# First-layer attention: the row-maximum matmuls move two chunks further ahead of the scores, with the key blocks and PSUM bank rotation rescheduled to match

A Trainium2 kernel in raw Bass, reviewed for correctness before it was run.

## The reference

~~~python
import numpy as np
import jax
import jax.numpy as jnp
def _softmax(x, axis=-1):
    return jax.nn.softmax(x, axis=axis)
def _gelu(x):
    return jax.nn.gelu(x, approximate=True)
def _silu(x):
    return jax.nn.silu(x)
def _sigmoid(x):
    return jax.nn.sigmoid(x)
def _layernorm(x, axis=-1, eps=1e-05):
    m = jnp.mean(x, axis=axis, keepdims=True)
    v = jnp.var(x, axis=axis, keepdims=True)
    return (x - m) / jnp.sqrt(v + eps)
def _scatter_add(tgt, idx, src, axis=0):
    return tgt.at[idx].add(src)
def _segment_sum(src, seg, n):
    return jax.ops.segment_sum(src, seg, n)
kernel_name = 'mk_seq_preln_d2_jaxref_r8_ee3305'
def setup_inputs(seed: int=0):
    np.random.seed(seed)
    _w = jnp.asarray
    def _L0_attn_setup():
        import jax, jax.numpy as jnp
        import numpy as np
        import math
        D_MODEL, N_HEADS, D_K, D_C, D_HR = (128, 8, 128, 32, 32)
        B, S = (4, 256)
        key = jax.random.key(seed)
        ks = jax.random.split(key, 17)
        def lin(k, fan_in, fan_out):
            lim = 1.0 / math.sqrt(fan_in)
            kw, kb = jax.random.split(k)
            W = jax.random.uniform(kw, (fan_in, fan_out), jnp.float32, -lim, lim)
            b = jax.random.uniform(kb, (fan_out,), jnp.float32, -lim, lim)
            return (W, b)
        W_DQ, b_DQ = lin(ks[0], D_MODEL, D_C)
        W_UQ, b_UQ = lin(ks[1], D_C, N_HEADS * D_K)
        W_DKV, b_DKV = lin(ks[2], D_MODEL, D_C)
        W_UK, b_UK = lin(ks[3], D_C, N_HEADS * D_K)
        W_UV, b_UV = lin(ks[4], D_C, N_HEADS * D_K)
        W_QR, b_QR = lin(ks[5], D_C, N_HEADS * D_HR)
        W_KR, b_KR = lin(ks[6], D_MODEL, D_HR)
        W_O, b_O = lin(ks[7], N_HEADS * D_K, D_MODEL)
        h_t = jax.random.normal(ks[8], (B, S, D_MODEL), jnp.float32)
        return {'h_t': h_t, 'W_DQ': W_DQ, 'b_DQ': b_DQ, 'W_UQ': W_UQ, 'b_UQ': b_UQ, 'W_DKV': W_DKV, 'b_DKV': b_DKV, 'W_UK': W_UK, 'b_UK': b_UK, 'W_UV': W_UV, 'b_UV': b_UV, 'W_QR': W_QR, 'b_QR': b_QR, 'W_KR': W_KR, 'b_KR': b_KR, 'W_O': W_O, 'b_O': b_O}
    _L0_attn_in = _L0_attn_setup()
    def _L0_ffn_setup():
        import jax, jax.numpy as jnp
        import numpy as np
        TOP_K = 2
        key = jax.random.key(seed)
        ks = jax.random.split(key, 6)
        B, S, D, BN, E = (32, 256, 128, 64, 8)
        return {'x': jax.random.normal(ks[0], (B, S, D), dtype=jnp.float32), 'gate_w': jax.random.normal(ks[1], (E, D), dtype=jnp.float32) * 0.02, 'down_w': jax.random.normal(ks[2], (E, BN, D), dtype=jnp.float32) * 0.02, 'down_b': jax.random.normal(ks[3], (E, BN), dtype=jnp.float32) * 0.02, 'up_w': jax.random.normal(ks[4], (E, D, BN), dtype=jnp.float32) * 0.02, 'up_b': jax.random.normal(ks[5], (E, D), dtype=jnp.float32) * 0.02}
    _L0_ffn_in = _L0_ffn_setup()
    def _L1_attn_setup():
        import jax, jax.numpy as jnp
        import numpy as np
        HEADS = 16
        DIM_HEAD = 64
        ANCHORS = 64
        DIM = 128
        INNER = HEADS * DIM_HEAD
        SCALE = DIM_HEAD ** (-0.5)
        key = jax.random.key(seed)
        ks = jax.random.split(key, 5)
        b, n = (8, 512)
        x = jax.random.normal(ks[0], (b, n, DIM), dtype=jnp.float32)
        W_emb = jax.random.normal(ks[1], (2 * INNER, DIM), dtype=jnp.float32) * DIM ** (-0.5)
        W_anchor = jax.random.normal(ks[2], (ANCHORS, DIM_HEAD), dtype=jnp.float32) * DIM_HEAD ** (-0.5)
        W_out = jax.random.normal(ks[3], (DIM, INNER), dtype=jnp.float32) * INNER ** (-0.5)
        b_out = jnp.zeros((DIM,), dtype=jnp.float32)
        return {'x': x, 'W_emb': W_emb, 'W_anchor': W_anchor, 'W_out': W_out, 'b_out': b_out}
    _L1_attn_in = _L1_attn_setup()
    def _L1_ffn_setup():
        import jax, jax.numpy as jnp
        import numpy as np
        B, S, D, M, E, K = (2, 256, 128, 176, 8, 2)
        key = jax.random.key(seed)
        k0, k1, k2, k3, k4 = jax.random.split(key, 5)
        scale = 0.02
        return {'x': jax.random.normal(k0, (B, S, D), dtype=jnp.float32), 'w_gate': jax.random.normal(k1, (D, E), dtype=jnp.float32) * scale, 'w_g': jax.random.normal(k2, (E, D, M), dtype=jnp.float32) * scale, 'w_u': jax.random.normal(k3, (E, D, M), dtype=jnp.float32) * scale, 'w_d': jax.random.normal(k4, (E, M, D), dtype=jnp.float32) * scale}
    _L1_ffn_in = _L1_ffn_setup()
    _d = {'L0_attn_h_t': _L0_attn_in['h_t'], 'L0_attn_W_DQ': _L0_attn_in['W_DQ'], 'L0_attn_b_DQ': _L0_attn_in['b_DQ'], 'L0_attn_W_UQ': _L0_attn_in['W_UQ'], 'L0_attn_b_UQ': _L0_attn_in['b_UQ'], 'L0_attn_W_DKV': _L0_attn_in['W_DKV'], 'L0_attn_b_DKV': _L0_attn_in['b_DKV'], 'L0_attn_W_UK': _L0_attn_in['W_UK'], 'L0_attn_b_UK': _L0_attn_in['b_UK'], 'L0_attn_W_UV': _L0_attn_in['W_UV'], 'L0_attn_b_UV': _L0_attn_in['b_UV'], 'L0_attn_W_QR': _L0_attn_in['W_QR'], 'L0_attn_b_QR': _L0_attn_in['b_QR'], 'L0_attn_W_KR': _L0_attn_in['W_KR'], 'L0_attn_b_KR': _L0_attn_in['b_KR'], 'L0_attn_W_O': _L0_attn_in['W_O'], 'L0_attn_b_O': _L0_attn_in['b_O'], 'L0_ffn_gate_w': _L0_ffn_in['gate_w'], 'L0_ffn_down_w': _L0_ffn_in['down_w'], 'L0_ffn_down_b': _L0_ffn_in['down_b'], 'L0_ffn_up_w': _L0_ffn_in['up_w'], 'L0_ffn_up_b': _L0_ffn_in['up_b'], 'L1_attn_W_emb': _L1_attn_in['W_emb'], 'L1_attn_W_anchor': _L1_attn_in['W_anchor'], 'L1_attn_W_out': _L1_attn_in['W_out'], 'L1_attn_b_out': _L1_attn_in['b_out'], 'L1_ffn_w_gate': _L1_ffn_in['w_gate'], 'L1_ffn_w_g': _L1_ffn_in['w_g'], 'L1_ffn_w_u': _L1_ffn_in['w_u'], 'L1_ffn_w_d': _L1_ffn_in['w_d']}
    _x0 = _d['L0_attn_h_t']
    _d['L0_attn_h_t'] = jax.random.normal(jax.random.fold_in(jax.random.key(seed), 1), (1, 2048, 128), dtype=_x0.dtype)
    del _x0
    return _d
def reference(L0_attn_h_t, L0_attn_W_DQ, L0_attn_b_DQ, L0_attn_W_UQ, L0_attn_b_UQ, L0_attn_W_DKV, L0_attn_b_DKV, L0_attn_W_UK, L0_attn_b_UK, L0_attn_W_UV, L0_attn_b_UV, L0_attn_W_QR, L0_attn_b_QR, L0_attn_W_KR, L0_attn_b_KR, L0_attn_W_O, L0_attn_b_O, L0_ffn_gate_w, L0_ffn_down_w, L0_ffn_down_b, L0_ffn_up_w, L0_ffn_up_b, L1_attn_W_emb, L1_attn_W_anchor, L1_attn_W_out, L1_attn_b_out, L1_ffn_w_gate, L1_ffn_w_g, L1_ffn_w_u, L1_ffn_w_d):
    def _L0_attn_ref(h_t, W_DQ, b_DQ, W_UQ, b_UQ, W_DKV, b_DKV, W_UK, b_UK, W_UV, b_UV, W_QR, b_QR, W_KR, b_KR, W_O, b_O):
        import jax, jax.numpy as jnp
        import numpy as np
        import math
        D_MODEL, N_HEADS, D_K, D_C, D_HR = (128, 8, 128, 32, 32)
        B, S = (4, 256)
        b, s, _ = h_t.shape
        c_q = h_t @ W_DQ + b_DQ
        c_kv = h_t @ W_DKV + b_DKV
        q_c = (c_q @ W_UQ + b_UQ).reshape(b, s, N_HEADS, D_K).transpose(0, 2, 1, 3)
        k_c = (c_kv @ W_UK + b_UK).reshape(b, s, N_HEADS, D_K).transpose(0, 2, 1, 3)
        v_c = (c_kv @ W_UV + b_UV).reshape(b, s, N_HEADS, D_K).transpose(0, 2, 1, 3)
        q_r = (c_q @ W_QR + b_QR).reshape(b, s, N_HEADS, D_HR).transpose(0, 2, 1, 3)
        k_r = (h_t @ W_KR + b_KR)[:, None, :, :]
        k_r = jnp.broadcast_to(k_r, (b, N_HEADS, s, D_HR))
        q = jnp.concatenate([q_c, q_r], axis=-1)
        k = jnp.concatenate([k_c, k_r], axis=-1)
        scale = 1.0 / math.sqrt(D_K + D_HR)
        scores = jnp.einsum('bhsd,bhtd->bhst', q, k) * scale
        attn = jax.nn.softmax(scores, axis=-1)
        o = jnp.einsum('bhst,bhtd->bhsd', attn, v_c)
        o = o.transpose(0, 2, 1, 3).reshape(b, s, N_HEADS * D_K)
        return o @ W_O + b_O
    def _L0_ffn_ref(x, gate_w, down_w, down_b, up_w, up_b):
        import jax, jax.numpy as jnp
        import numpy as np
        TOP_K = 2
        pooled = x.mean(axis=1)
        gate = jax.nn.softmax(pooled @ gate_w.T, axis=-1)
        top_w, top_i = jax.lax.top_k(gate, TOP_K)
        top_w = top_w / (top_w.sum(axis=-1, keepdims=True) + 1e-08)
        Wd = down_w[top_i]
        bd = down_b[top_i]
        Wu = up_w[top_i]
        bu = up_b[top_i]
        h = jax.nn.gelu(jnp.einsum('bsd,bkcd->bksc', x, Wd) + bd[:, :, None, :], approximate=False)
        h = h * top_w[:, :, None, None]
        out = jnp.einsum('bksc,bkdc->bsd', h, Wu)
        out = out + (top_w[:, :, None] * bu).sum(axis=1)[:, None, :]
        return out
    def _L1_attn_ref(x, W_emb, W_anchor, W_out, b_out):
        import jax, jax.numpy as jnp
        import numpy as np
        HEADS = 16
        DIM_HEAD = 64
        ANCHORS = 64
        DIM = 128
        INNER = HEADS * DIM_HEAD
        SCALE = DIM_HEAD ** (-0.5)
        b, n, _ = x.shape
        emb = x @ W_emb.T
        qk, v = jnp.split(emb, 2, axis=-1)
        qk = qk.reshape(b, n, HEADS, DIM_HEAD).transpose(0, 2, 1, 3)
        v = v.reshape(b, n, HEADS, DIM_HEAD).transpose(0, 2, 1, 3)
        anchor_B = qk @ W_anchor.T * SCALE
        attn = jax.nn.softmax(anchor_B, axis=-1)
        s = jnp.sum(attn, axis=-2)
        recip = s ** (-1.0)
        recip = jnp.where(jnp.isinf(recip), 0.0, recip)
        out = jnp.einsum('bhna,bhnd->bhad', attn, v)
        out = recip[..., None] * out
        out = jnp.einsum('bhna,bhad->bhnd', attn, out)
        out = out.transpose(0, 2, 1, 3).reshape(b, n, INNER)
        return out @ W_out.T + b_out
    def _L1_ffn_ref(x, w_gate, w_g, w_u, w_d):
        import jax, jax.numpy as jnp
        import numpy as np
        B, S, D, M, E, K = (2, 256, 128, 176, 8, 2)
        scores = x @ w_gate
        topk_scores, topk_idx = jax.lax.top_k(scores, K)
        topk_probs = jax.nn.softmax(topk_scores, axis=-1)
        gating = jnp.sum(jax.nn.one_hot(topk_idx, E, dtype=topk_probs.dtype) * topk_probs[..., None], axis=-2)
        hidden = jax.nn.silu(jnp.einsum('bsd,edm->ebsm', x, w_g)) * jnp.einsum('bsd,edm->ebsm', x, w_u)
        expert_out = jnp.einsum('ebsm,emd->ebsd', hidden, w_d)
        y = jnp.einsum('bse,ebsd->bsd', gating, expert_out)
        return y
    x = L0_attn_h_t
    x = x + _L0_attn_ref(_layernorm(x, axis=-1), L0_attn_W_DQ, L0_attn_b_DQ, L0_attn_W_UQ, L0_attn_b_UQ, L0_attn_W_DKV, L0_attn_b_DKV, L0_attn_W_UK, L0_attn_b_UK, L0_attn_W_UV, L0_attn_b_UV, L0_attn_W_QR, L0_attn_b_QR, L0_attn_W_KR, L0_attn_b_KR, L0_attn_W_O, L0_attn_b_O)
    x = x + _L0_ffn_ref(_layernorm(x, axis=-1), L0_ffn_gate_w, L0_ffn_down_w, L0_ffn_down_b, L0_ffn_up_w, L0_ffn_up_b)
    x = x + _L1_attn_ref(_layernorm(x, axis=-1), L1_attn_W_emb, L1_attn_W_anchor, L1_attn_W_out, L1_attn_b_out)
    x = x + _L1_ffn_ref(_layernorm(x, axis=-1), L1_ffn_w_gate, L1_ffn_w_g, L1_ffn_w_u, L1_ffn_w_d)
    return x
_drawn_inputs = setup_inputs
def setup_inputs(seed=0):
    import zlib
    import numpy as np
    out = dict(_drawn_inputs(seed))
    spreads = {'L1_attn_b_out': (0.0, 0.1)}
    factors = {'L0_attn_W_DQ': 8.0,
     'L0_attn_b_DQ': 8.0,
     'L0_attn_W_UQ': 8.0,
     'L0_attn_b_UQ': 8.0,
     'L0_attn_W_DKV': 8.0,
     'L0_attn_b_DKV': 2.761,
     'L0_attn_W_UK': 8.0,
     'L0_attn_b_UK': 8.0,
     'L0_attn_W_QR': 8.0,
     'L0_attn_b_QR': 8.0,
     'L0_attn_W_KR': 8.0,
     'L0_attn_b_KR': 8.0,
     'L0_ffn_gate_w': 2.871,
     'L0_ffn_down_w': 4.33,
     'L0_ffn_down_b': 8.0,
     'L0_ffn_up_w': 4.204,
     'L0_ffn_up_b': 2.973,
     'L1_attn_W_anchor': 8.0,
     'L1_ffn_w_gate': 8.0,
     'L1_ffn_w_g': 8.0,
     'L1_ffn_w_u': 8.0,
     'L1_ffn_w_d': 8.0}
    for name, (base, spread) in spreads.items():
        noise = np.random.default_rng([zlib.crc32(name.encode()), seed]).standard_normal(out[name].shape)
        drawn = base * np.exp(spread * noise) if base else spread * noise
        out[name] = jnp.asarray(drawn.astype(out[name].dtype))
    for name, factor in factors.items():
        out[name] = (out[name] * factor).astype(out[name].dtype)
    return out
~~~

## The kernel before

This version passed the check below.

Parts that the change does not touch are left out, as marked.

~~~python
from contextlib import ExitStack
import concourse.bass as bass
from concourse import mybir
ALU = mybir.AluOpType
ACT = mybir.ActivationFunctionType
AX = mybir.AxisListType
F32 = mybir.dt.float32
F32R = mybir.dt.float32r
U32 = mybir.dt.uint32
P = 128
BLK = 512
TPB = BLK // P
EPS = 1e-5
def build_kernel(nc, d, out):
    S, D = d["L0_attn_h_t"].shape[1:]
    NT = S // P
    NB = S // BLK
    C = d["L0_attn_W_DQ"].shape[1]
    H = d["L0_attn_W_QR"].shape[1] // C
    DK = d["L0_attn_W_UQ"].shape[1] // H
    C1 = C + 1
    KW = 2 * C
    SCALE = float(DK + C) ** -0.5
    assert D == P and DK == P and NT == 16 and H == 8 and C == 32
    ctx = ExitStack()
    with ctx:
        def sb(name, shape, dt=F32):
            return ctx.enter_context(nc.sbuf_tensor(name, shape, dt))
        def sem(name):
            return ctx.enter_context(nc.semaphore(name))
        ps = ctx.enter_context(nc.psum_tensor("ps", [P, 8, BLK], F32))
        X = sb("X", [P, NT, D])
# ... lines 33 to 35 left out
        E = d["L0_ffn_gate_w"].shape[0]
        BN = d["L0_ffn_down_w"].shape[1]
        A = d["L1_attn_W_anchor"].shape[0]
        H1 = d["L1_attn_W_out"].shape[1] // A
        HP = H1 // 2
        M1 = d["L1_ffn_w_g"].shape[2]
        CH = E * M1 // P
        NS = NB * CH
        assert E == 8 and 2 * BN == P and 2 * A == P and E * M1 == CH * P
        gate0 = sb("gate0", [E, D])
        with nc.sbuf_tensor("prb2", [P, H1, A], F32) as prb2:
# ... lines 47 to 69 left out
        with nc.sbuf_tensor("gT", [P, S], F32R) as gT:
# ... lines 71 to 74 left out
        def sb(name, shape, dt=F32, stack=prep):
            return stack.enter_context(nc.sbuf_tensor(name, shape, dt))
# ... lines 77 to 93 left out
        def sb(name, shape, dt=F32):
            return ctx.enter_context(nc.sbuf_tensor(name, shape, dt))
# ... lines 96 to 119 left out
        def sb(name, shape, dt=F32, stack=attn):
            return stack.enter_context(nc.sbuf_tensor(name, shape, dt))
        SH, ONE0, ONE1 = 3 * C, 3 * C + 1, 3 * C + 3
        KBUF = 3
# ... lines 124 to 132 left out
        q_cols = sb("q_cols", [P, NB, BLK], F32R)
        val = sb("val", [P, NT, C])
        proj = sb("proj", [P, H, D])
        ones_v = sb("ones_v", [P, C])
        mean_v = sb("mean_v", [P, 1])
        nmx = sb("nmx", [P, 2, TPB], F32R)
        E_SH, E_ONE, M_KEY, M_CQ, M_KK, B_CQ, B_CQM = range(7)
        ld_x = [sem(f"ld_x{b}") for b in range(NB)]
        ld_k, ld_p, ld_u, ld_q, ld_w = sem("ld_k"), sem("ld_p"), sem("ld_u"), sem("ld_q"), sem("ld_w")
        N_LD_K, N_LD_P, N_LD_U, N_LD_Q, N_LD_W = 3, 7, 4, 4, 5
        N_ONES, N_CONST = 16, 18
        s_const, s_zero, s_unit = sem("s_const"), sem("s_zero"), sem("s_unit")
        s_st, s_mv, s_ve, s_rstd, s_hn = sem("s_st"), sem("s_mv"), sem("s_ve"), sem("s_rstd"), sem("s_hn")
        s_hT_ps, s_hT = sem("s_hT_ps"), sem("s_hT")
        s_wT_ps, s_wT, s_place = sem("s_wT_ps"), sem("s_wT"), sem("s_place")
        s_a_ps, s_wah, s_wal, s_kb_ps, s_kb = sem("s_a_ps"), sem("s_wah"), sem("s_wal"), sem("s_kb_ps"), sem("s_kb")
        s_bkm = sem("s_bkm")
        s_kk_ps, s_cq_ps, s_val_ps = sem("s_kk_ps"), sem("s_cq_ps"), sem("s_val_ps")
        s_kkh, s_cqh, s_kk, s_cq, s_val, s_qcol = (sem(n) for n in ("s_kkh", "s_cqh", "s_kk", "s_cq", "s_val", "s_qcol"))
        s_g_ps, s_g, s_b_ps, s_gb, s_gbias = sem("s_g_ps"), sem("s_g"), sem("s_b_ps"), sem("s_gb"), sem("s_gbias")
        RING = NT
        CPB = NT // 2
        NBLK = H * NB
        NCHUNK = NBLK * CPB
        NG = P // C
        NW = NT // (2 * NG)
        LEAD = CPB + 2
        KLEAD = NB
        U = 7
        A_BANK = (4, 2)
        KB_AT = H * C1
        prob = sb("prob", [P, RING, BLK])
        part = sb("part", [P, 2, NG, BLK])
        pair = sb("pair", [P, 2, BLK])
        den_sb = sb("den_sb", [P, BLK])
        den = sb("den", [P, 2, TPB])
        mx = sb("mx", [P, 2, TPB, 4])
        u_sb = sb("u_sb", [P, 2, BLK])
        rden = sb("rden", [P, 2, TPB])
        s_aside = sem("s_aside")
        s_kps, s_kh, s_key = sem("s_kps"), sem("s_kh"), sem("s_key")
        s_mps, s_mrd, s_sel = sem("s_mps"), sem("s_mrd"), sem("s_nmx")
        s_shift = sem("s_shift")
        s_sc, s_exp, s_pv, s_sum = sem("s_sc"), sem("s_exp"), sem("s_pv"), sem("s_sum")
        s_late, s_pair = sem("s_late"), sem("s_pair")
        def begun(n):
            return 4 if n == 0 else 5 * n + 4
        def paired(n):
            return 5 * n + 7
        s_join = sem("s_join")
        s_usb, s_ops, s_rden, s_acc = sem("s_usb"), sem("s_ops"), sem("s_rden"), sem("s_acc")
        s_ones, s_densb, s_dend = sem("s_ones"), sem("s_densb"), sem("s_dend")
        s_den_ps, DEN_PS0 = s_place, 1
        SUMS_AT, OUT_AT = 1, 6
        BANK, BEFORE, holds = {}, {}, {}
        def place_item(item, bank):
            BANK[item], BEFORE[item], holds[bank] = bank, holds.get(bank), item
        turn = 0
        for x in range(2 * LEAD):
            place_item(("rows", x), 3 + x % 4)
        for n in range(NBLK):
            todo = []
            for slot in range(CPB):
                lin = CPB * n + slot + LEAD
                if lin < NCHUNK:
                    todo += [("rows", 2 * lin), ("rows", 2 * lin + 1)]
                if slot == 0 and n + KLEAD < NBLK:
                    todo += [("keys", n + KLEAD)] + ([("queries", n + 2)] if n < 2 else [])
                if slot == 5 and n == 0:
                    todo += [("folded", 0), ("folded", 1)]
                if slot == SUMS_AT and 2 <= n < NBLK - 1:
                    todo.append(("sums", n - 2))
                if slot == OUT_AT and 2 <= n < NBLK - 1:
                    todo.append(("out", n - 2))
            for item in todo:
                place_item(item, 3 + turn % 4)
                turn += 1
        for item, bank in ((("sums", NBLK - 3), 4), (("out", NBLK - 3), 6), (("sums", NBLK - 2), 5), (("norm", 0), 3),
                           (("out", NBLK - 2), 5), (("sums", NBLK - 1), 6), (("norm", 1), 4), (("out", NBLK - 1), 5)):
            place_item(item, bank)
        attn.close()
        late = ctx.enter_context(ExitStack())
        def sb(name, shape, dt=F32):
            return late.enter_context(nc.sbuf_tensor(name, shape, dt))
        hT_hi = sb("hT_hi", [P, S], F32R)
        hT_lo = sb("hT_lo", [P, S], F32R)
        w_hi = [sb(f"w_hi{n}", [P, E * M1], F32R) for n in range(3)]
        with ExitStack() as over:
            w_lo = [over.enter_context(nc.sbuf_tensor(f"w_lo{n}", [P, E * M1], F32R)) for n in range(3)]
        w_raw = [sb(f"w_raw{n}", [P, E * M1]) for n in range(3)]
        cen = emb[:, :, :].rearrange("p (b t) d -> p b (t d)", b=2).rearrange("p b (h a) -> p b h a", a=A)
        prb_hT = hT[:, :, :].rearrange("p (b x) n -> p b (x n)", b=2).rearrange("p b (h a) -> p b h a", a=A)
        prb = [prb_hT[:, 0], prb_hT[:, 1], prb2[:, :, :]]
        nrm = [sb("nrm0", [P, H1, A]), hid0[:, :, :].rearrange("p x n -> p (x n)").rearrange("p (h a) -> p h a", a=A), nrm2]
        phalf = [t.rearrange("p (h a) -> p h a", a=A // 2)
# ... lines 228 to 239 left out
        gw = sb("gw", [P, NB, TPB, E])
        def layernorm(tag, wait_x, whole, by_scalar=NB, signals=None, first=0):
            names = ("st", "mv", "ve", "rstd", "hn", "ps", "hT", "lo") + (("nmr", "hns") if by_scalar < NB else ())
            s = signals or {n: sem(f"s_{tag}_{n}") for n in names}
            def normed(eng, b):
                if b < by_scalar:
                    eng.wait_ge(s["hn"], TPB * (first + b + 1))
                else:
                    eng.wait_ge(s["hns"], TPB * (b - by_scalar + 1))
            def on_vector_stats(dve, b):
# ... lines 250 to 252 left out
                if b >= 2:
                    dve.wait_ge(s["rstd"], first + b - 1)
                    if b - 2 >= by_scalar:
                        dve.wait_ge(s["nmr"], 2 * (b - 2 - by_scalar) + 1)
                for i in range(TPB):
                    dve.wait_ge(s["st"], TPB * (first + b) + i + 1)
                    dve.bn_aggr(mv[:, b % 2, i, :], stats[:, b % 2, i, :]).then_inc(s["mv"], 1)
            def on_gpsimd(pool, b):
                pool.wait_ge(s["mv"], TPB * (first + b + 1))
                if b >= 2:
                    normed(pool, b - 2)
                pool.tensor_scalar(vare[:, b % 2, :], mv[:, b % 2, :, 1], EPS, None, ALU.add).then_inc(s["ve"], 1)
                pool.wait_ge(s["ve"], first + b + 1)
                pool.tensor_tensor(rstd[:, b % 2, :], vare[:, b % 2, :], mhalf[:, :], ALU.pow).then_inc(s["rstd"], 1)
                if b >= by_scalar:
                    pool.tensor_scalar(nmr[:, b % 2, :], mv[:, b % 2, :, 0], -1.0, None, ALU.mult).then_inc(s["nmr"], 1)
                    pool.wait_ge(s["nmr"], 2 * (b - by_scalar) + 1)
                    pool.wait_ge(s["rstd"], first + b + 1)
                    pool.tensor_tensor(nmr[:, b % 2, :], nmr[:, b % 2, :], rstd[:, b % 2, :], ALU.mult).then_inc(s["nmr"], 1)
            def norm(eng, b):
                if b >= by_scalar:
                    eng.wait_ge(s["nmr"], 2 * (b - by_scalar + 1))
                else:
                    eng.wait_ge(s["rstd"], first + b + 1)
                for i in range(TPB):
                    t = TPB * b + i
                    if b >= by_scalar:
                        eng.activation(hn[:, t, :], X[:, t, :], ACT.Identity, bias=nmr[:, b % 2, i:i + 1],
                                       scale=rstd[:, b % 2, i:i + 1]).then_inc(s["hns"], 1)
                    else:
                        eng.tensor_scalar(hn[:, t, :], X[:, t, :], mv[:, b % 2, i, 0:1], rstd[:, b % 2, i:i + 1],
                                          ALU.subtract, ALU.mult).then_inc(s["hn"], 1)
# ... lines 285 to 289 left out
            def on_scalar(act, b, bank):
                act.wait_ge(s["ps"], first + b + 1)
                if whole:
                    act.activation(hT[:, b, :], ps[:, bank, :], ACT.Copy, accum_out=hsum[:, b:b + 1]).then_inc(s["hT"], 1)
                else:
                    act.copy(hT_hi[:, b * BLK:(b + 1) * BLK], ps[:, bank, :]).then_inc(s["hT"], 1)
            def on_vector_lo(dve, b, bank):
                cols = slice(b * BLK, (b + 1) * BLK)
                dve.wait_ge(s["hT"], first + b + 1)
                dve.tensor_tensor(hT_lo[:, cols], ps[:, bank, :], hT_hi[:, cols].bitcast(F32), ALU.subtract).then_inc(s["lo"], 1)
            return s, on_vector_stats, on_gpsimd, norm, on_tensor, on_scalar, on_vector_lo, normed
# ... lines 301 to 308 left out
        V_BANK = (1, 3, 2, 3)
        s_g1, s_whi, s_wlo, s_xo = sem("s_g1"), sem("s_whi"), sem("s_wlo"), sem("s_xo")
        TOP, EXPD, IDX, OH0, OH1, CW0, CW1 = range(7)
        AT_GATE, AT_LOGIT, AT_OH, AT_POOL, AT_GB, AT_BIAS = P, P + E, P + 2 * E, P + C, 2 * P, 3 * P
        AT_TW = D + E
        s_sc1, s_d1, s_e1, s_gt_ps, s_gt, s_gtl, s_z0 = (sem(n) for n in ("s_sc1", "s_d1", "s_e1", "s_gt_ps", "s_gt", "s_gtl", "s_z0"))
        fin = w_v[:, :, :].rearrange("p (x h) d -> p x (h d)", x=TPB)[:, 0:2, :]
        with nc.sbuf_tensor("pT", [P, HP, S], F32) as pT:
# ... lines 317 to 323 left out
        GB, GR, G_FIRST, G_LAST = 1, 6, 4, 3
        ROWS0 = GB * CH + G_FIRST
        gT_rows = sb("gT_rows", [E, (NB - GB) * BLK])
        g_rows = nc.dram_tensor("g_rows", [E, (NB - GB) * BLK], F32, kind="Internal").ap()
# ... lines 328 to 341 left out
        DLAG = 3
        GATE_STEPS, READ_SCORES, DIFF = 11, 2, 4
        NORM_BANK, SCORE_BANK, GATE_BANK = (4, 5, 4, 7), (6, 7, 6, 7), (0, 7, 7, 7)
        SCALE1 = float(A) ** -0.5
        LAG1 = 3
        FMAX = 3.4028234663852886e38
# ... lines 348 to 355 left out
        with nc.Block() as block:
# ... lines 357 to 444 left out
            def _(act):
# ... lines 446 to 478 left out
                def latents_hi(b, bank):
                    act.wait_ge(s_kk_ps, b + 1)
                    act.activation(kk[:, b * BLK:(b + 1) * BLK], ps[:, bank, :], ACT.Identity, bias=b_kk[:, 1:2],
                                   scale=unit[:, M_KK:M_KK + 1]).then_inc(s_kkh, 1)
                def queries_hi(b, bank):
                    act.wait_ge(s_cq_ps, b + 1)
                    act.activation(q_rows[:, b, :], ps[:, bank, :], ACT.Identity, bias=unit[:, B_CQM:B_CQM + 1],
# ... lines 486 to 489 left out
                def folded():
                    for m in range(2):
                        act.wait_ge(s_g_ps, m + 1)
                        act.copy(proj[:, 4 * m:4 * (m + 1), :], ps[:, BANK["folded", m], :].rearrange("p (h n) -> p h n", h=4)).then_inc(s_g, 1)
                def keys_hi(e, bank):
                    h, b = e // NB, e % NB
                    if e == 4 * NB:
# ... lines 497 to 506 left out
                def sums_out(n):
# ... lines 508 to 510 left out
                    if n < NBLK - 1:
                        act.copy(den_sb[:, 0:P], ps[:, BANK["sums", n], 0:P]).then_inc(s_densb, 1)
                    else:
                        act.copy(den_sb[:, :].rearrange("r (i p) -> r i p", i=TPB),
                                 ps[:, BANK["sums", n], :].rearrange("r (p i) -> r i p", i=TPB)).then_inc(s_densb, 1)
                def exponential(n, t):
                    g = NT * n + t
# ... lines 518 to 533 left out
                weights_T(0)
                weights_T(1)
                latents_hi(1, U)
                queries_hi(0, 3)
                rows_T(2)
                absorbed_hi(0)
                rows_T(3)
                act.wait_ge(s_kb, 2)
                keys_hi(0, 3)
                keys_hi(1, 5)
                weights_T(2)
                latents_hi(2, 0)
                latents_hi(3, 2)
                keys_hi(2, U)
                keys_hi(3, 0)
                act.wait_ge(s_b_ps, 2)
                act.copy(g_bias[:, :], ps[:, 1, 0:D]).then_inc(s_gbias, 1)
                absorbed_hi(1)
                queries_hi(1, 0)
                for n in range(NBLK):
                    for t in range(NT):
                        if t == 4 and n >= 1:
                            sums(n - 1)
                        if t == 2 * SUMS_AT + 2 and n >= 2:
                            sums_out(n - 2)
                        if t == 10 and n == NBLK - 1:
                            sums_out(n - 1)
                        if t == 2 and n + KLEAD < H * NB:
                            keys_hi(n + KLEAD, BANK["keys", n + KLEAD])
                            if n < 2:
                                queries_hi(n + 2, BANK["queries", n + 2])
                        if t == 12 and n == 0:
                            folded()
                        exponential(n, t)
                        if n == NBLK - 1 and t == 10:
                            ln0_act(act, 0, 3)
                ln0_act(act, 1, 4)
                sums_out(NBLK - 1)
                sums(NBLK - 1)
                act.wait_ge(s_an_ps, 1)
                act.wait_ge(s_aside, NB + 1)
                act.copy(anchors2[0:A, 0:A], ps[0:A, 0, 0:A]).then_inc(s_an, 1)
                act.copy(anchors2[A:P, A:P], ps[0:A, 0, 0:A]).then_inc(s_an, 1)
                act.activation(gate0T[:, :], ps[:, 0, AT_GATE:AT_GATE + E], ACT.Copy, scale=1.0 / S).then_inc(s_an, 1)
                act.wait_ge(s_up_ps, 1)
                act.copy(up_x[:, :, :], ps[:, 7, :].rearrange("p (j n) -> p j n", j=E // 2)).then_inc(s_upx, 1)
                ln0_act(act, 2, 3)
                def anchors_hi(m):
                    act.wait_ge(s_wa_ps, m + 1)
                    act.copy(w_a_hi[:, m * BLK:(m + 1) * BLK], ps[:, 7 - 2 * m, :]).then_inc(s_wa2, 1)
                def values1(r):
                    act.wait_ge(s_wv_ps, r + 1)
                    act.copy(w_v[:, bass.ds(8 * (r // 2) + r % 2, 4, step=2), :],
                             ps[:, V_BANK[r], :].rearrange("p (h n) -> p h n", h=4)).then_inc(s_wv, 1)
                def hidden(b):
                    act.wait_ge(s_h0_ps, b + 1)
                    if b >= 2:
                        act.wait_ge(s_y0_ps, b - 1)
# ... lines 592 to 700 left out
            def _(pool):
# ... lines 702 to 754 left out
                def add_bias(b):
                    pool.wait_ge(s_gbias, 1)
                    xb = X[:, TPB * b:TPB * (b + 1), :]
                    pool.tensor_tensor(xb, xb, g_bias[:, :].unsqueeze(1).to_broadcast([P, TPB, D]), ALU.add).then_inc(s_aside, 1)
                def spread_row(r, rows):
                    v = spread_f[r:r + rows, :, :]
                    step(pool.affine_select(out=v, in_=v, compare_op=ALU.is_equal, fill=0.0, base=0,
# ... lines 762 to 773 left out
                add_bias(3)
                def tiles(n, first, count):
                    at = (NT * n + first) % RING
                    return prob[:, at:at + count, :]
# ... lines 778 to 864 left out
            def _(dve):
# ... lines 866 to 877 left out
                def latents_lo(b, bank):
                    cols = slice(b * BLK, (b + 1) * BLK)
                    dve.wait_ge(s_kkh, b + 1)
                    dve.scalar_tensor_tensor(out=kk[:, cols], in0=ps[:, bank, :], scalar=b_kk[:, 0:1], in1=kk[:, cols].bitcast(F32),
                                             op0=ALU.add, op1=ALU.subtract).then_inc(s_kk, 1)
                def queries_lo(b, bank):
                    dve.wait_ge(s_cqh, b + 1)
                    dve.scalar_tensor_tensor(out=q_rows[:, b, :], in0=ps[:, bank, :], scalar=unit[:, B_CQ:B_CQ + 1],
                                             in1=q_rows[:, b, :].bitcast(F32), op0=ALU.add, op1=ALU.subtract).then_inc(s_cq, 1)
                def absorbed_lo(m):
                    dve.wait_ge(s_wah, m + 1)
                    heads = slice(4 * m, 4 * (m + 1))
                    dve.tensor_tensor(wa_lo[:, heads, :], ps[:, A_BANK[m], :].rearrange("p (h c) -> p h c", h=4),
                                      wa_hi[:, heads, :].bitcast(F32), ALU.subtract).then_inc(s_wal, 1)
                def keys_lo(e, bank):
                    h, b = e // NB, e % NB
                    part_of = key[:, h % KBUF, b * BLK:(b + 1) * BLK]
# ... lines 895 to 910 left out
                def minus_max(n):
                    dve.wait_ge(s_mrd, 2 * CPB * (n + 1))
                    if n >= 2:
                        dve.wait_ge(s_shift, 16 * (n - 1))
# ... lines 915 to 932 left out
                def denominators(n):
                    if n < NBLK - 1:
                        dve.wait_ge(s_dend, 16 * NG * (n + 1))
                        dve.reciprocal(rden[:, n % 2, :], den[:, n % 2, :]).then_inc(s_rden, 1)
                    else:
                        dve.wait_ge(s_den_ps, DEN_PS0 + 1)
                        dve.reciprocal(rden[:, n % 2, :], ps[:, BANK["sums", n], 0:TPB]).then_inc(s_rden, 1)
                def accumulate(n):
                    k = n % NB
# ... lines 942 to 945 left out
                    for i in range(TPB):
                        xt = X[:, TPB * k + i, :]
                        last = dve.scalar_tensor_tensor(out=xt, in0=ps[:, BANK["out", n], i * P:(i + 1) * P], scalar=rden[:, n % 2, i:i + 1], in1=xt,
                                                        op0=ALU.mult, op1=ALU.add)
                    last.then_inc(s_acc, 1)
# ... lines 951 to 964 left out
                norm(3)
                latents_lo(1, U)
                queries_lo(0, 3)
                absorbed_lo(0)
                key_biases(0, 6)
                keys_lo(0, 3)
                keys_lo(1, 5)
                latents_lo(2, 0)
                chunk_max(0)
                latents_lo(3, 2)
                chunk_max(1)
                keys_lo(2, U)
                keys_lo(3, 0)
                for lin in range(2, CPB):
                    chunk_max(lin)
                    if lin == 4:
                        dve.wait_ge(s_b_ps, 1)
                        dve.wait_ge(ld_w, 16 * N_LD_W)
                        dve.tensor_tensor(g_b[:, :], ps[0:1, 1, 0:D], b_o[:, :], ALU.add).then_inc(s_gb, 1)
                minus_max(0)
                queries_lo(1, 0)
                absorbed_lo(1)
                key_biases(1, 1)
                for lin in range(CPB, LEAD):
                    chunk_max(lin)
                for n in range(NBLK):
                    for slot in range(CPB):
                        lin = CPB * n + slot + LEAD
                        if lin < NCHUNK:
                            chunk_max(lin)
                        if slot == 0 and n >= 1:
                            add_pair(n - 1, 1)
                        if slot == 1 and n + KLEAD < H * NB:
                            keys_lo(n + KLEAD, BANK["keys", n + KLEAD])
                            if n < 2:
                                queries_lo(n + 2, BANK["queries", n + 2])
                        if slot == 2 and n == 0:
                            values()
                        if slot == 5 and n < NBLK - 1:
                            minus_max(n + 1)
                        if slot == OUT_AT and 2 <= n < NBLK - 1:
                            denominators(n - 2)
                            accumulate(n - 2)
                        if slot == 7 and n < NBLK - 1:
                            add_pair(n, 0)
                        if n == NBLK - 2 and slot == 7:
                            ln0_stats(dve, 0)
                        if n == NBLK - 1:
                            if slot == 0:
                                ln0_norm(dve, 0)
                            elif slot == 3:
                                denominators(n - 2)
                                accumulate(n - 2)
                                ln0_stats(dve, 1)
                            elif slot == 5:
                                ln0_norm(dve, 1)
                            elif slot == 7:
                                denominators(n - 1)
                                accumulate(n - 1)
                                ln0_stats(dve, 2)
                ln0_norm(dve, 2)
                denominators(NBLK - 1)
                accumulate(NBLK - 1)
                ln0_stats(dve, 3)
                dve.wait_ge(ln0["hT"], NB + 3)
                dve.tensor_reduce(hsum[:, NB:NB + 1], hsum[:, 0:NB - 1], AX.X, ALU.add).then_inc(s_pooled, 1)
# ... lines 1031 to 1118 left out
                dve.scalar_tensor_tensor(out=asum[:, 3, :], in0=asum[:, 1, :], scalar=FMAX, in1=asum[:, 2, :],
                                         op0=ALU.min, op1=ALU.mult).then_inc(s_as, 1)
                dve.wait_ge(s_as, 4)
                for m in range(2):
# ... lines 1123 to 1132 left out
                def gate_top(b):
# ... lines 1134 to 1138 left out
                    last.then_inc(s_d1, 1)
                    dve.wait_ge(s_d1, first + 1)
                    for t in range(TPB):
                        last = dve.max_index(idx1[:, t, :], top1[:, t, :], sc1[:, t, :])
                    last.then_inc(s_d1, 1)
                    dve.wait_ge(s_d1, first + READ_SCORES)
                    dve.tensor_copy(idf1[:, b % 2, :, :], idx1[:, :, :]).then_inc(s_d1, 1)
                    dve.tensor_tensor(pd[:, b % 2, 0, :], top1[:, :, 1], top1[:, :, 0], ALU.subtract).then_inc(s_d1, 1)
                def gate_weights(b):
                    first = GATE_STEPS * b
                    dve.wait_ge(s_d1, first + DIFF)
                    for k in range(2):
                        dve.tensor_tensor(eq[:, k, :, :], io, idf1[:, b % 2, :, k:k + 1].to_broadcast([P, TPB, E]), ALU.is_equal).then_inc(s_d1, 1)
                    dve.wait_ge(s_e1, b + 1)
                    for k, sign in ((0, -0.5), (1, 0.5)):
                        dve.tensor_scalar(pd[:, b % 2, 2 + k, :], pd[:, b % 2, 1, :], sign, 0.5, ALU.mult, ALU.add).then_inc(s_d1, 1)
                    dve.wait_ge(s_d1, first + 8)
                    for k in range(2):
                        dve.tensor_tensor(eq[:, 2 + k, :, :], eq[:, k, :, :], pd[:, b % 2, 2 + k, :].unsqueeze(2).to_broadcast([P, TPB, E]),
                                          ALU.mult).then_inc(s_d1, 1)
                    dve.wait_ge(s_d1, first + 10)
                    dve.tensor_tensor(gw[:, b, :, :], eq[:, 2, :, :], eq[:, 3, :, :], ALU.add).then_inc(s_d1, 1)
                def gates_lo(b):
# ... lines 1162 to 1218 left out
            def _(pe):
# ... lines 1220 to 1224 left out
                def weights_T(j, w):
                    for h in range(H):
                        last = pe.transpose(ps[:, 4 + j, h * C1:(h + 1) * C1], w[:, h * DK:(h + 1) * DK], ident[0:C1, 0:C1])
                    last.then_inc(s_wT_ps, 1)
                def spin(count, bank):
                    for _ in range(count):
                        pe.matmul(ps[:, bank, 0:P], ident[:, :], ident[:, :], start=True, stop=True)
                def latents(b, bank):
                    pe.matmul(ps[:, bank, :], w_kk[:, :], hT[:, b, :], start=True, stop=True).then_inc(s_kk_ps, 1)
                def queries(b, bank):
                    pe.matmul(ps[:, bank, :], w_cq[:, :], hT[:, b, :], start=True, stop=True).then_inc(s_cq_ps, 1)
                def values(t):
# ... lines 1237 to 1248 left out
                def folded():
                    for h in range(H):
# ... lines 1251 to 1253 left out
                        if h % 4 == 3:
                            last.then_inc(s_g_ps, 1)
                def chunks_read(count):
                    pe.wait_ge(s_mrd, 2 * min(count, NCHUNK))
                def keys(e, bank):
                    h, b = e // NB, e % NB
                    cols = kk[:, b * BLK:(b + 1) * BLK]
                    pe.matmul(ps[:, bank, :], wa_hi[:, h, :], cols, start=True, stop=False)
                    pe.matmul(ps[:, bank, :], wa_lo[:, h, :], cols, start=False, stop=True).then_inc(s_kps, 1)
                def half_rows(lin, j):
                    n, c = lin // CPB, lin % CPB
                    h, k = n // NB, n % NB
# ... lines 1266 to 1271 left out
                    pe.matmul(ps[:, BANK["rows", 2 * lin + j], :], q_rows[:, k, i * P:(i + 1) * P], key[:, h % KBUF, c0:c0 + BLK],
                              start=True, stop=True).then_inc(s_mps, 1)
                def rows(lin):
                    half_rows(lin, 0)
                    half_rows(lin, 1)
                def scores(n, t):
# ... lines 1278 to 1282 left out
                    pe.matmul(ps[:, g % 3, :], key[:, n // NB % KBUF, t * P:(t + 1) * P], q_cols[:, n % NB, :],
                              start=True, stop=True).then_inc(s_sc, 1)
                def bank_read(item):
                    kind, x = BEFORE[item]
                    if kind == "rows":
# ... lines 1288 to 1348 left out
                def last_denominators():
                    pe.wait_ge(s_densb, NBLK)
                    for i in range(TPB):
                        last = pe.matmul(ps[:, BANK["sums", NBLK - 1], i:i + 1], den_sb[:, i * P:(i + 1) * P], mean_v[:, :], start=True, stop=True)
                    last.then_inc(s_den_ps, 1)
                pe.wait_ge(s_const, 2)
# ... lines 1355 to 1365 left out
                latents(1, U)
                queries(0, 3)
                rows_T(2)
                pe.wait_ge(s_wT, 2)
# ... lines 1370 to 1376 left out
                pe.wait_ge(s_cq, 1)
                keys(0, 3)
                pe.wait_ge(s_kk, 2)
                keys(1, 5)
                pe.wait_ge(ld_w, 16 * N_LD_W)
                pe.wait_ge(s_kb, 1)
# ... lines 1383 to 1386 left out
                latents(3, 2)
                rows(0)
                pe.wait_ge(s_wT, 3)
                rows(1)
                pe.wait_ge(s_kk, 3)
                keys(2, U)
                pe.wait_ge(s_kk, 4)
                keys(3, 0)
                chunks_read(1)
                rows(2)
                chunks_read(2)
                rows(3)
                for h in range(H):
                    last = pe.matmul(ps[0:1, 1, 0:D], uvT[:, h, C:C1], w_o[:, h, :], start=(h == 0), stop=(h == H - 1))
                last.then_inc(s_b_ps, 1)
                chunks_read(3)
                rows(4)
                chunks_read(4)
                rows(5)
                absorbed(1)
                chunks_read(5)
                rows(6)
                pe.wait_ge(s_gb, 1)
                key_biases(1, 1)
                pe.wait_ge(s_const, N_ONES)
                pe.matmul(ps[:, 1, 0:D], ones_row[:, :], g_b[:, :], start=True, stop=True).then_inc(s_b_ps, 1)
                chunks_read(6)
                rows(7)
                queries(1, 0)
                for t in range(2 * TPB):
                    values(t)
                chunks_read(7)
                rows(8)
                chunks_read(8)
                rows(9)
                for t in range(2 * TPB, 3 * TPB):
                    values(t)
                pe.wait_ge(s_kb, 3)
                pe.wait_ge(s_gbias, 1)
                pe.wait_ge(s_cq, 2)
                pe.wait_ge(s_wal, 2)
                for n in range(NBLK):
                    for slot in range(CPB):
                        lin = CPB * n + slot + LEAD
                        scores(n, 2 * slot)
                        if lin < NCHUNK:
                            bank_read(("rows", 2 * lin))
                            half_rows(lin, 0)
                        scores(n, 2 * slot + 1)
                        if lin < NCHUNK:
                            bank_read(("rows", 2 * lin + 1))
                            half_rows(lin, 1)
                        if slot == 0 and n + KLEAD < H * NB:
                            bank_read(("keys", n + KLEAD))
                            keys(n + KLEAD, BANK["keys", n + KLEAD])
                            if n < 2:
                                bank_read(("queries", n + 2))
                                queries(n + 2, BANK["queries", n + 2])
                        if slot == 1 and n == 0:
                            for t in range(3 * TPB, NT):
                                last = values(t)
                            last.then_inc(s_val_ps, 1)
                        if slot == 5 and n == 0:
                            bank_read(("folded", 0))
                            bank_read(("folded", 1))
                            folded()
                        if slot == OUT_AT and 2 <= n < NBLK - 1:
                            output(n - 2)
                        if slot == 6:
                            weighted(n, 0)
                        if slot == 1 and n >= 1:
                            weighted(n - 1, 1)
                        if slot == SUMS_AT and n >= 2:
                            totals(n - 2)
                        if n == NBLK - 1:
                            if slot == 2:
                                output(n - 2)
                            elif slot == 4:
                                totals(n - 1)
                                bank_read(("norm", 0))
                                ln0_pe(pe, 0, 3)
                            elif slot == 7:
                                output(n - 1)
                                last_totals(2)
                                bank_read(("norm", 1))
                                ln0_pe(pe, 1, 4)
                                weigh(n, range(2 * NG, 3 * NG))
# ... lines 1474 to 1493 left out
                def anchor_weights(m):
                    if m == 0:
                        pe.wait_ge(s_upx, 1)
                    else:
                        pe.wait_ge(s_acc, NBLK)
                    for q in range(4):
                        last = pe.matmul(ps[:, 7 - 2 * m, q * P:(q + 1) * P], emb[:, 4 * m + q, :], anchors2[:, :], start=True, stop=True)
                    last.then_inc(s_wa_ps, 1)
                def value(r, q):
                    h = 8 * (r // 2) + 2 * q + r % 2
                    side = slice((h % 2) * A, (h % 2 + 1) * A)
                    return pe.matmul(ps[:, V_BANK[r], q * P:(q + 1) * P], emb[side, HP + h // 2, :], w_oT[side, h // 2, :], start=True, stop=True)
                def values1(r):
                    if r == 1:
                        pe.wait_ge(s_sdT, 1)
                    elif r == 2:
                        pe.wait_ge(s_suT, 1)
                    else:
                        pe.wait_ge(s_wv, 2)
                    for q in range(4):
# ... lines 1514 to 1636 left out
                for h in range(H1):
                    if h % 8 == 0:
                        pe.wait_ge(s_yT0 if h == 0 else s_yT, 1)
                    half = slice((h % 2) * A, (h % 2 + 1) * A)
                    hp = h // 2
# ... lines 1642 to 1769 left out
_INS = ['L0_attn_h_t', 'L0_attn_W_DQ', 'L0_attn_b_DQ', 'L0_attn_W_UQ', 'L0_attn_b_UQ', 'L0_attn_W_DKV',
# ... lines 1771 to 1774 left out
_OUTS = [((1, 2048, 128), 'float32')]
def kernel(**inputs):
# ... lines 1777 to 1782 left out
    for name in _INS:
        a = _np.ascontiguousarray(inputs[name])
        arrays[f"in_{name}_dram"] = a
        tensors[name] = nc.dram_tensor(f"in_{name}_dram", a.shape, _mybir.dt.from_np(a.dtype), kind="ExternalInput").ap()
    outs = []
    for i, (shape, dtype) in enumerate(_OUTS):
        dt = _mybir.dt.from_np(_np.dtype(dtype))
        outs.append(nc.dram_tensor(f"out_{i}_dram", shape, dt, kind="ExternalOutput").ap())
# ... lines 1791 to 1795 left out
~~~

## The change

The change makes the row-maximum pass run two chunks further ahead, so that the negated maxima of block n+1 are ready at slot 3 of block n instead of slot 5. The shift DMA then has more time before the next block's scores need it. Block 0 catches up by doing two chunks in slots 1 and 3, and the keys run five blocks ahead instead of four, with block 0 producing key blocks 4 and 5. Two helpers, `row_pairs` and `key_parts`, give the bank placement and all three engines the same schedule.

~~~diff
--- before.py
+++ after.py
@@ -156,9 +156,18 @@
         NCHUNK = NBLK * CPB
         NG = P // C
         NW = NT // (2 * NG)
         LEAD = CPB + 2
-        KLEAD = NB
+        AHEAD = 2
+        KLEAD = NB + 1
+        def row_pairs(n, slot):
+            first = CPB * n + slot + LEAD + (min(slot // 2, AHEAD) if n == 0 else AHEAD)
+            count = 2 if n == 0 and slot in range(1, 2 * AHEAD, 2) else 1
+            return [lin for lin in range(first, first + count) if lin < NCHUNK]
+        def key_parts(n, slot):
+            if n == 0 and slot in (0, 4):
+                return [NB + slot // 4]
+            return [n + KLEAD] if slot == 0 and n + KLEAD < H * NB else []
         U = 7
         A_BANK = (4, 2)
         KB_AT = H * C1
         prob = sb("prob", [P, RING, BLK])
@@ -192,13 +201,13 @@
             place_item(("rows", x), 3 + x % 4)
         for n in range(NBLK):
             todo = []
             for slot in range(CPB):
-                lin = CPB * n + slot + LEAD
-                if lin < NCHUNK:
+                for lin in row_pairs(n, slot):
                     todo += [("rows", 2 * lin), ("rows", 2 * lin + 1)]
-                if slot == 0 and n + KLEAD < NBLK:
-                    todo += [("keys", n + KLEAD)] + ([("queries", n + 2)] if n < 2 else [])
+                todo += [("keys", e) for e in key_parts(n, slot)]
+                if slot == 0 and n < 2:
+                    todo.append(("queries", n + 2))
                 if slot == 5 and n == 0:
                     todo += [("folded", 0), ("folded", 1)]
                 if slot == SUMS_AT and 2 <= n < NBLK - 1:
                     todo.append(("sums", n - 2))
@@ -557,12 +566,13 @@
                         if t == 2 * SUMS_AT + 2 and n >= 2:
                             sums_out(n - 2)
                         if t == 10 and n == NBLK - 1:
                             sums_out(n - 1)
-                        if t == 2 and n + KLEAD < H * NB:
-                            keys_hi(n + KLEAD, BANK["keys", n + KLEAD])
-                            if n < 2:
-                                queries_hi(n + 2, BANK["queries", n + 2])
+                        if t % 2 == 0 and t >= 2:
+                            for e in key_parts(n, t // 2 - 1):
+                                keys_hi(e, BANK["keys", e])
+                        if t == 2 and n < 2:
+                            queries_hi(n + 2, BANK["queries", n + 2])
                         if t == 12 and n == 0:
                             folded()
                         exponential(n, t)
                         if n == NBLK - 1 and t == 10:
@@ -988,20 +998,19 @@
                 for lin in range(CPB, LEAD):
                     chunk_max(lin)
                 for n in range(NBLK):
                     for slot in range(CPB):
-                        lin = CPB * n + slot + LEAD
-                        if lin < NCHUNK:
+                        for lin in row_pairs(n, slot):
                             chunk_max(lin)
                         if slot == 0 and n >= 1:
                             add_pair(n - 1, 1)
-                        if slot == 1 and n + KLEAD < H * NB:
-                            keys_lo(n + KLEAD, BANK["keys", n + KLEAD])
-                            if n < 2:
-                                queries_lo(n + 2, BANK["queries", n + 2])
+                        for e in key_parts(n, slot - 1):
+                            keys_lo(e, BANK["keys", e])
+                        if slot == 1 and n < 2:
+                            queries_lo(n + 2, BANK["queries", n + 2])
                         if slot == 2 and n == 0:
                             values()
-                        if slot == 5 and n < NBLK - 1:
+                        if slot == 5 - AHEAD and n < NBLK - 1:
                             minus_max(n + 1)
                         if slot == OUT_AT and 2 <= n < NBLK - 1:
                             denominators(n - 2)
                             accumulate(n - 2)
@@ -1426,23 +1435,27 @@
                 pe.wait_ge(s_cq, 2)
                 pe.wait_ge(s_wal, 2)
                 for n in range(NBLK):
                     for slot in range(CPB):
-                        lin = CPB * n + slot + LEAD
+                        lins = row_pairs(n, slot)
                         scores(n, 2 * slot)
-                        if lin < NCHUNK:
+                        for lin in lins[:1]:
                             bank_read(("rows", 2 * lin))
                             half_rows(lin, 0)
                         scores(n, 2 * slot + 1)
-                        if lin < NCHUNK:
+                        for lin in lins[:1]:
                             bank_read(("rows", 2 * lin + 1))
                             half_rows(lin, 1)
-                        if slot == 0 and n + KLEAD < H * NB:
-                            bank_read(("keys", n + KLEAD))
-                            keys(n + KLEAD, BANK["keys", n + KLEAD])
-                            if n < 2:
-                                bank_read(("queries", n + 2))
-                                queries(n + 2, BANK["queries", n + 2])
+                        for lin in lins[1:]:
+                            for j in range(2):
+                                bank_read(("rows", 2 * lin + j))
+                                half_rows(lin, j)
+                        for e in key_parts(n, slot):
+                            bank_read(("keys", e))
+                            keys(e, BANK["keys", e])
+                        if slot == 0 and n < 2:
+                            bank_read(("queries", n + 2))
+                            queries(n + 2, BANK["queries", n + 2])
                         if slot == 1 and n == 0:
                             for t in range(3 * TPB, NT):
                                 last = values(t)
                             last.then_inc(s_val_ps, 1)
~~~

## The check

The check is the build for the chip, then a run in the instruction-level simulator with its race detector on. The run must end, and the outputs must be finite and agree with the reference within bounds. The ways it can end:

A. it passes
B. a data race: two accesses to the same memory (SBUF, PSUM or DRAM) that nothing orders, a PSUM bank conflict among them
C. a semaphore race: a wait that different increments can meet, or an increment or clear that is not ordered with a wait and can change what the wait sees
D. deadlock or hang: instructions wait on each other for ever, whether the build finds the cycle, the simulator stops, or the run times out
E. NaN or inf turns up in an output or on the way
F. wrong values: finite, but they differ from the reference by more than the check allows
G. a read of memory that was never written or still holds another tile's data, or an access out of bounds
H. the build refuses the kernel: no space, an operand or instruction that the hardware rules do not allow, or a check of the builder such as low-precision accumulation
I. the chip stops the program with an error

## The review, before the run

Constants: NB=4, CPB=8, NBLK=32, NCHUNK=256, LEAD=10, AHEAD=2, KLEAD=5.

**Chunk coverage: safe.** For n=0, `row_pairs` gives [10], [11,12], [13], [14,15], [16], [17], [18], [19]. Block 1 starts at 8+10+2=20. Chunks are contiguous, and the last one, 255, falls at n=30 slot 3.

**Key coverage: safe.** `key_parts` gives 4 and 5 at n=0 (slots 0 and 4), then n+5 up to 31 at n=26. PE, ACT (`t // 2 - 1`) and DVE (`slot - 1`) all visit them in ascending order. Key block 4h+3 is made at block 4h-2, and its first row chunk 32h+4 comes at block 4h-1 slot 0.

**Key buffer reuse: safe.** Head h's first key block is written at block 4h-5. Head h-3, which shares its buffer with KBUF=3, was last scored in block 4h-9. The ACT write follows a PE matmul issued after that.

**Maxima: safe.** `minus_max(n+1)` at slot 3 needs chunk 8n+15, which is that slot's chunk. Block n+2 starts overwriting the other half of `mx` only at slot 4. The `s_shift` wait covers blocks up to n-1, whose maxima were produced at least a block earlier.

**Queries: safe as data.** Among the row chunks, query block 2 is first used by chunk 16, now at slot 4 of block 0. Block 3 is first used among them by chunk 24, at n=1 slot 4.

**PSUM banks 3 to 6 in block 0: the least trusted place.** Placement restarts at `turn = 0`:

- Slot 0: rows 20 in bank 3, rows 21 in bank 4, keys 4 in bank 5, queries 2 in bank 6.
- Slot 1, now two chunks: rows 22 in bank 3, rows 23 in bank 4, rows 24 in bank 5, rows 25 in bank 6.

So `BEFORE["rows", 24]` is `("keys", 4)`, and `BEFORE["rows", 25]` is `("queries", 2)`. On PE, slot 1 then runs `for lin in lins[1:]`, where lin=12. `bank_read(("rows", 24))` must therefore hold PE until bank 5's last reader is done. That reader is `keys_lo(4, 5)` on DVE. The body of `bank_read` is hidden, but the earlier version already had keys 4 as the previous holder for rows 24 and passed, so the wait has to cover that read.

DVE's program at n=0, slot 1 is:

- `for lin in row_pairs(n, slot): chunk_max(lin)`, which runs `chunk_max(11)` and then `chunk_max(12)`;
- only afterwards `for e in key_parts(n, slot - 1): keys_lo(e, BANK["keys", e])`, which runs `keys_lo(4)`, followed by `queries_lo(2)`.

`chunk_max(12)` reads the result of rows 24, so it needs `s_mps` at 25. PE issues that matmul only after `keys_lo(4)`. DVE issues `keys_lo(4)` only after `chunk_max(12)`. Each in-order queue waits for the other.

ACT cannot break the cycle. It can finish `keys_hi(4)` and `queries_hi(2)` at t=2 and the exponentials through t=3. It then waits for `scores(0, 4)`, which lies behind the blocked PE instruction. Rows 25 behind queries 2 would form the same cycle.

In the earlier version slot 1 had only chunk 11, in banks 3 and 4. `keys_lo(4)` preceded `chunk_max(12)`, which came in slot 2, so no cycle existed.

**Later trips.** Steady-state slots have one chunk. Slot 3 of block 0 also doubles up, but its banks follow row chunks that DVE reads earlier in order. Key block 5 sits in bank 3 and is followed by `folded(1)`; DVE reaches `keys_lo(5)` at slot 5 without needing that bank. Only the doubled slot 1 closes a loop.

**Numerics, shapes, dtypes and allocation.** Apart from their PSUM banks and the waits on them, the instructions themselves are unchanged; otherwise only their order moves. Nothing before the stall looks newly racy or unwritten.

Chances: A 3%, B 2%, C 1%, D 91%, E 0.5%, F 1%, G 0.5%, H 0.5%, I 0.5%.

Forecast: D.

## The result

The version deadlocked.

~~~text
DeadlockException: Deadlock detected!
simulate(): machine quiescent with 65 timeline(s) still parked — deadlock:
  core 0 I-2643: parked on SemWait { wait: SyncWait { sync_type: semaphore, id: 137, ant_name: Some("s_cq"), wait_mode: sem_ge_imm, wait_value: Some(3), wait_reg: None }, receive_overhead_ns: 35 }
  core 0 I-2645: parked on DeviceAcquire { device: Engine { engine: Pool, component: WAIT_STAGE }, role: OTHER, parts: DeviceParts { mask: 65535, mode: 0 } }
  core 0 I-3665: parked on SemWait { wait: SyncWait { sync_type: semaphore, id: 149, ant_name: Some("s_mps"), wait_mode: sem_ge_imm, wait_value: Some(25), wait_reg: None }, receive_overhead_ns: 7 }
  core 0 I-3667: parked on DeviceAcquire { device: Engine { engine: DVE, component: WAIT_STAGE }, role: OTHER, parts: DeviceParts { mask: 65535, mode: 0 } }
  core 0 I-3669: parked on DeviceAcquire { device: Engine { engine: DVE, component: WAIT_STAGE }, role: OTHER, parts: DeviceParts { mask: 65535, mode: 0 } }
  core 0 I-3671: parked on DeviceAcquire { device: Engine { engine: DVE, component: WAIT_STAGE }, role: OTHER, parts: DeviceParts { mask: 65535, mode: 0 } }
  core 0 I-3673: parked on DeviceAcquire { device: Engine { engine: DVE, component: WAIT_STAGE }, role: OTHER, parts: DeviceParts { mask: 65535, mode: 0 } }
  core 0 I-3675: parked on DeviceAcquire { device: Engine { engine: DVE, component: WAIT_STAGE }, role: OTHER, parts: DeviceParts { mask: 65535, mode: 0 } }
  core 0 I-3677: parked on DeviceAcquire { device: Engine { engine: DVE, component: WAIT_STAGE }, role: OTHER, parts: DeviceParts { mask: 65535, mode: 0 } }
  core 0 I-3679: parked on DeviceAcquire { device: Engine { engine: DVE, component: WAIT_STAGE }, role: OTHER, parts: DeviceParts { mask: 65535, mode: 0 } }
  core 0 I-3681: parked on DeviceAcquire { device: Engine { engine: DVE, component: WAIT_STAGE }, role: OTHER, parts: DeviceParts { mask: 65535, mode: 0 } }
  core 0 I-3689: parked on DeviceAcquire { device: Engine { engine: DVE, component: ISSUE_QUEUE }, role: OTHER, parts: DeviceParts { mask: 65535, mode: 0 } }
  core 0 I-524: parked on SemWait { wait: SyncWait { sync_type: semaphore, id: 153, ant_name: Some("s_sc"), wait_mode: sem_ge_imm, wait_value: Some(5), wait_reg: None }, receive_overhead_ns: 8 }
  core 0 I-526: parked on DeviceAcquire { device: Engine { engine: Activation, component: WAIT_STAGE }, role: OTHER, parts: DeviceParts { mask: 65535, mode: 0 } }
  core 0 I-528: parked on DeviceAcquire { device: Engine { engine: Activation, component: W
~~~

## The repair

A later version passed the same check. Against the failing version:

~~~diff
--- before.py
+++ after.py
@@ -993,26 +993,29 @@
                         dve.tensor_tensor(g_b[:, :], ps[0:1, 1, 0:D], b_o[:, :], ALU.add).then_inc(s_gb, 1)
                 minus_max(0)
                 queries_lo(1, 0)
                 absorbed_lo(1)
                 key_biases(1, 1)
                 for lin in range(CPB, LEAD):
                     chunk_max(lin)
                 for n in range(NBLK):
                     for slot in range(CPB):
-                        for lin in row_pairs(n, slot):
+                        lins = row_pairs(n, slot)
+                        for lin in lins[:1]:
                             chunk_max(lin)
                         if slot == 0 and n >= 1:
                             add_pair(n - 1, 1)
                         for e in key_parts(n, slot - 1):
                             keys_lo(e, BANK["keys", e])
                         if slot == 1 and n < 2:
                             queries_lo(n + 2, BANK["queries", n + 2])
+                        for lin in lins[1:]:
+                            chunk_max(lin)
                         if slot == 2 and n == 0:
                             values()
                         if slot == 5 - AHEAD and n < NBLK - 1:
                             minus_max(n + 1)
                         if slot == OUT_AT and 2 <= n < NBLK - 1:
                             denominators(n - 2)
                             accumulate(n - 2)
                         if slot == 7 and n < NBLK - 1:
                             add_pair(n, 0)
~~~

## Which parts matter

Each of these was run through the same check:

- only the part of the repair at lines 1002 to 1002 (from `for lin in row_pairs(n, slot):`) of the failing version: deadlocked, as before

## Why

The fault is an ordering cycle between the PE queue and the DVE queue in block 0, slot 1. This is the first slot where `row_pairs` returns two chunks. With n=0 and slot=1, `first` is 0+1+10+0 = 11, so the list is [11, 12].

**The bank.** In the main loop, placement starts at `turn = 0` with bank `3 + turn % 4`. Slot 0 places rows 20 in bank 3, rows 21 in bank 4, keys 4 in bank 5 and queries 2 in bank 6. Slot 1 places rows 22, 23, 24 and 25 in banks 3, 4, 5 and 6. So `BEFORE["rows", 24]` is `("keys", 4)`.

**PE order.** PE issues `keys(4)` and `queries(2)` at the end of slot 0. In slot 1 it issues rows 22 and 23, then enters `for lin in lins[1:]:` and calls `bank_read(("rows", 24))` before `half_rows(12, 0)`. The waiter is rows 24. What it waits for is the last read of bank 5, which is `keys_lo(4)` on DVE.

**DVE order.** In slot 1 the failing version ran `for lin in row_pairs(n, slot):` in full, so `chunk_max(11)` and `chunk_max(12)` both came ahead of `keys_lo(4)` and `queries_lo(2)`. `chunk_max(12)` needs rows 24. `keys_lo(4)` is behind it in the same in-order stream.

**The message.**
- DVE is parked on `s_mps` at 25. Each half row adds one, so 25 means rows 24 (2·12+1).
- I-524, with Activation instructions queued behind it, is parked on `s_sc` at 5. That is `scores(0, 4)`, which PE issues in slot 2.
- I-2643, with a Pool instruction queued behind it, is parked on `s_cq` at 3. Blocks 0 and 1 gave two increments before the loop. The third is `queries_lo(2)`, also behind `chunk_max(12)`.

The `s_sc` and `s_cq` waits are consequences. The printed text is cut off before any PE entry.

In the version before the change, chunk 12 stood alone in slot 2, after `keys_lo(4)` in slot 1, so the same bank dependency was harmless.

**The repair.** DVE now runs `for lin in lins[:1]:`, then `keys_lo` and `queries_lo`, then `for lin in lins[1:]:`. `keys_lo(4)`, whose body is left out, follows `keys(4)` on PE and `keys_hi(4)` on ACT, and neither of these stands behind rows 24 or `chunk_max(12)`. After it and `queries_lo(2)`, PE can write rows 24 and 25, and `chunk_max(12)` can proceed. This removes the cycle itself; no wait was dropped. Elsewhere it changes nothing: lists longer than one occur only at n=0 in slots 1 and 3, and in slot 3 nothing runs between the two loops. The second loop still precedes `minus_max(n + 1)`, which needs the chunk.

**The partial run.** Only the `lins[:1]` part was applied, and it deadlocked. That version never reads chunks 12 and 15 at all. With two `s_mrd` increments per chunk, `minus_max(1)` asks for 32 but at most 28 can have arrived. So it fails even without the original cycle. It shows that the second loop is needed, not that the first is useless.

**Not settled.** The body of `chunk_max` and parts of `bank_read` and `half_rows` are left out, so the exact semaphore PE stops on is not shown. Where the partial version stopped first is also not shown.

## On a chip

It would hang on a chip as well. The Trainium skill (PSUM — Partial Sum Buffer) says that VectorE's queue is strict FIFO and that TensorE's matmuls start and complete in program order, so no later VectorE instruction and no later matmul could step past the blocked one. No chip run is shown.

## The review in hindsight

The review forecast D and named the actual cycle. The deciding step was to number the bank rotation in block 0 and find `("keys", 4)` before `("rows", 24)`. It then wrote out DVE's slot 1 order, with `chunk_max(12)` ahead of `keys_lo(4)`. It predicted two of the three semaphore waits that the printed message shows: `s_mps` at 25 on DVE, and ACT stopped at `scores(0, 4)`, which is `s_sc` at 5.

It also closed the gap left by the hidden body of `bank_read` soundly. The earlier version had the same previous holder for rows 24 and passed, so the wait had to cover the read by `keys_lo(4)`. Its remark that the doubled slot 3 closes no loop fits the repair, which leaves the order in that slot unchanged. No real flaw appears in the part that decided the case.

## What to carry to other kernels

When a schedule gives one slot more work than before, write out that slot in order for each engine and compare the orders. If a producer must wait for a buffer's last reader, that reader must not stand behind the consumer of the producer's new result in an in-order queue. Check this for every reuse of the rotating banks in the irregular first trips, since a helper that keeps all engines on the same list of items does not keep them in the same order within a slot. When splitting a loop to fix such an order, make sure that every item is still run, because a dropped item loses its increments.
